# A change to a kernel

A Trainium2 kernel in raw Bass. Each change is traced through the code before it is run; then its result is given, and at the end why.

## The inputs

From the reference program:

~~~python
kernel_name = 'mk_adj_resnorm_d2_adj_r2_f175dc'
_drawn_inputs = setup_inputs
def setup_inputs(seed: int=0):
    np.random.seed(seed)
    _w = jnp.asarray
    def _rec_inputs():
        import jax
        import jax.numpy as jnp
        _gk = jax.random.key(seed)
        x = 7.22e-05 + 1 * jax.random.normal(jax.random.fold_in(_gk, 1), (4096, 256), jnp.float32)
        _w = (1.0 + jnp.arange(4096, dtype=jnp.float32)) ** (-0.5)
        _w = _w / _w.mean()
        _pij = jnp.clip(0.00195312 * _w[:, None] * _w[None, :], 0.0, 1.0)
        _a = jax.random.uniform(jax.random.fold_in(_gk, 2), (4096, 4096)) < _pij
        _a = jnp.logical_or(_a, jnp.eye(4096, dtype=bool))
        _af = _a.astype(jnp.float32)
        _af = _af * jax.random.uniform(jax.random.fold_in(_gk, 3), (4096, 4096), jnp.float32, 0.05, 1)
        adj = _af
        return (x, adj)
    x, adj = _rec_inputs()
    def _L0_gnn_setup():
        import jax, jax.numpy as jnp
        import numpy as np
        N, NFEAT, NHID = (8192, 256, 256)
        def _gc_layer(x, adj, W):
            support = adj @ x
            h = jnp.concatenate([x, support], axis=1)
            return h @ W
        key = jax.random.key(seed)
        k1, k2, k3, k4 = jax.random.split(key, 4)
        x = jax.random.normal(k1, (N, NFEAT), dtype=jnp.float32)
        adj = jax.random.uniform(k2, (N, N), dtype=jnp.float32)
        stdv1 = 1.0 / np.sqrt(NHID)
        W1 = jax.random.uniform(k3, (2 * NFEAT, NHID), dtype=jnp.float32, minval=-stdv1, maxval=stdv1)
        W2 = jax.random.uniform(k4, (2 * NHID, NHID), dtype=jnp.float32, minval=-stdv1, maxval=stdv1)
        return {'x': x, 'adj': adj, 'W1': W1, 'W2': W2}
    _L0_gnn_all = _L0_gnn_setup()
    _L0_gnn_in = {k: v for k, v in _L0_gnn_all.items() if k in ('W1', 'W2')}
    del _L0_gnn_all
    def _L1_gnn_setup():
        import jax, jax.numpy as jnp
        import numpy as np
        N = 4096
        D_IN = 256
        D_OUT = 256
        EDGE_P = 0.004
        def _xavier_uniform(key, fan_in, fan_out):
            bound = np.sqrt(6.0 / (fan_in + fan_out))
            return jax.random.uniform(key, (fan_in, fan_out), jnp.float32, -bound, bound)
        key = jax.random.key(seed)
        kx, ks, kw, ku = jax.random.split(key, 4)
        x = jax.random.normal(kx, (N, D_IN), dtype=jnp.float32)
        S = (jax.random.uniform(ks, (N, N), dtype=jnp.float32) < EDGE_P).astype(jnp.float32)
        W = _xavier_uniform(kw, D_IN, D_OUT)
        U = _xavier_uniform(ku, D_OUT, D_OUT)
        return {'x': x, 'S': S, 'W': W, 'U': U}
    _L1_gnn_all = _L1_gnn_setup()
    _L1_gnn_in = {k: v for k, v in _L1_gnn_all.items() if k in ('W', 'U')}
    del _L1_gnn_all
    return {'x': x, 'adj': adj, 'L0_gnn_W1': _L0_gnn_in['W1'], 'L0_gnn_W2': _L0_gnn_in['W2'], 'L1_gnn_W': _L1_gnn_in['W'], 'L1_gnn_U': _L1_gnn_in['U']}
def setup_inputs(seed=0):
    import zlib
    import numpy as np
    out = dict(_drawn_inputs(seed))
    spreads = {}
    factors = {}
    for name, (base, spread) in spreads.items():
        noise = np.random.default_rng([zlib.crc32(name.encode()), seed]).standard_normal(out[name].shape)
        drawn = base * np.exp(spread * noise) if base else spread * noise
        out[name] = jnp.asarray(drawn.astype(out[name].dtype))
    for name, factor in factors.items():
        out[name] = (out[name] * factor).astype(out[name].dtype)
    return out
~~~

## The kernel

This version passes the check below. Parts that the changes do not touch are left out, as marked.

~~~python
from contextlib import ExitStack
import concourse.bass as bass
from concourse import mybir
F32 = mybir.dt.float32
F32R = mybir.dt.float32r
BF16 = mybir.dt.bfloat16
ALU = mybir.AluOpType
ACT = mybir.ActivationFunctionType
AX = mybir.AxisListType
ds = bass.ds
P = 128
N = 4096
D = 256
FT = D // P
ROWS = 512
NB = N // ROWS
NT = N // P
TPB = ROWS // P
STEPS = 16
RAW = 4
CH = 512
NC = N // CH
HI, LO = 0, 1
EPS = 1e-5
BIG = 1e30
def is_static(v):
    return isinstance(v, int)
def convolution(nc, layer, keep, adjT, src_dram, x_rows, hT_dram, x1_dram):
# ... lines 29 to 31 left out
    W, WA, ident = keep["W"][layer], keep["WA"], keep["ident"]
    with ExitStack() as ctx:
        def sb(name, shape, dt):
            return ctx.enter_context(nc.sbuf_tensor(f"{name}{layer}", shape, dt))
        def ps(name):
            return ctx.enter_context(nc.psum_tensor(f"{name}{layer}", [P, 512], F32))
        def sem(name):
            return ctx.enter_context(nc.semaphore(f"{name}{layer}"))
        raw = sb("adj_raw", [P, RAW, 2 * ROWS], F32)
        adj = sb("adj_parts", [P, 2, 2, 2, ROWS], F32R)
# ... lines 42 to 52 left out
        proj_done, turn_done = sem("proj_done"), sem("turn_done")
# ... lines 54 to 64 left out
            y_ready, stats_ready, mv_ready = sem("y_ready"), sem("stats_ready"), sem("mv_ready")
            veps_ready, rstd_ready, x1_ready = sem("veps_ready"), sem("rstd_ready"), sem("x1_ready")
            x1T_hi, x1T_lo, att_done = sem("x1T_hi"), sem("x1T_lo"), sem("att_done")
        LAG = 1 if first else 2
        def walk(eng, step):
            for b in range(2):
                for j in range(STEPS):
                    step(b, j)
            with eng.Fori(2, NB) as b:
                for j in range(STEPS):
                    step(b, j)
            for b in range(NB, NB + LAG):
                for j in range(STEPS):
                    step(b, j)
        def live(b):
            return not is_static(b) or 0 <= b < NB
# ... lines 81 to 83 left out
            def step(b, j):
                e = b - 1
                if live(b):
                    g = STEPS * b + j
                    if not is_static(b) or g >= RAW:
                        sp.wait_ge(adj_lo, g - RAW + 1)
                    sp.dma_start(raw[:, j % RAW, :], adjT[ds(g, 1), :, :].rearrange("o p n -> (o p) n"))\
                        .then_inc(raw_in[j % RAW], 16)
                if not live(e):
                    return
                if j == 0:
                    if not is_static(e) or e >= 1:
                        sp.wait_ge(src_lo, e)
                    sp.dma_start(src_raw[:, :, :].rearrange("p f n -> p (f n)"),
                                 src_dram[ds(e, 1), :, :].rearrange("o p n -> (o p) n")).then_inc(src_in, 16)
                if not first and j in (1, 3, 5, 7):
                    k = j // 2
                    n = TPB * e + k
                    if not is_static(e) or n >= 2:
                        sp.wait_ge(y_ready, n - 1)
                    sp.dma_start(xn[:, k % 2, :], x_rows[ds(n, 1), :, :].rearrange("o p n -> (o p) n"))\
                        .then_inc(x_in[k % 2], 16)
            walk(sp, step)
        @block.gpsimd
        def _(pool):
            if first:
                return
            with pool.Fori(0, NB) as e:
                for k in range(TPB):
                    n = TPB * e + k
                    pool.wait_ge(veps_ready, n + 1)
                    nc.gpsimd.tensor_tensor(rstd[:, k % 2, :], veps[:, k % 2, :], keep["neg_half"][:, :],
                                            ALU.pow).then_inc(rstd_ready, 1)
        @block.scalar
        def _(act):
            def step(b, j):
# ... lines 120 to 151 left out
                if first:
# ... lines 153 to 163 left out
                    if j == 12:
                        for r in range(2):
                            act.wait_ge(turn_done, 2 * e + r + 1)
                            nc.scalar.activation(made[:, ds(TPB * e + 2 * r, 2), HI, :],
                                                 turnP[r][:, :].rearrange("p (t n) -> p t n", t=2),
                                                 ACT.Copy).then_inc(made_hi, 1)
                else:
                    if j in (7, 9, 11, 13):
# ... lines 172 to 176 left out
                    if j == 14:
                        act.wait_ge(turn_done, TPB * e + TPB)
                        if not is_static(e) or e >= 1:
                            act.wait_ge(outT_out, 16 * e)
                            act.wait_ge(x1T_lo, e)
                        for f in range(FT):
                            nc.scalar.activation(outT[:, f, :], turnP[f][:, :], ACT.Copy).then_inc(outT_ready, 1)
                        act.wait_ge(outT_ready, 2 * e + 2)
                        act.wait_ge(proj_done, TPB * e + TPB)
                        nc.scalar.activation(src[:, :, HI, :], outT[:, :, :], ACT.Copy).then_inc(x1T_hi, 1)
                        act.dma_start(hT_dram[ds(e, 1), :, :].rearrange("o p n -> (o p) n"),
                                      outT[:, :, :].rearrange("p f n -> p (f n)")).then_inc(outT_out, 16)
            walk(act, step)
            act.wait_ge(outT_out, 16 * NB)
            if not first:
                for s in range(2):
                    act.wait_ge(x1_out[s], 16 * NT // 2)
        @block.vector
        def _(dve):
            def low(out, value, high):
                return nc.vector.tensor_tensor(out, value, high, ALU.subtract)
            def step(b, j):
                e = b - 1
                if live(b):
                    g = STEPS * b + j
                    dve.wait_ge(adj_hi, g + 1)
                    low(adj[:, j % 2, LO, :, :], raw[:, j % RAW, :].rearrange("p (t n) -> p t n", t=2),
                        adj[:, j % 2, HI, :, :].bitcast(F32)).then_inc(adj_lo, 1)
                if not first and j == 2 and live(b - 2):
                    w = b - 2
                    for r in range(2):
                        dve.wait_ge(made_hi, 2 * w + r + 1)
                        low(made[:, ds(TPB * w + 2 * r, 2), LO, :],
                            projP[r][:, :].rearrange("p (t n) -> p t n", t=2),
                            made[:, ds(TPB * w + 2 * r, 2), HI, :].bitcast(F32)).then_inc(made_lo, 1)
                if not live(e):
                    return
                if j == 0:
                    for f in range(FT):
                        dve.wait_ge(agg_hi, 2 * e + f + 1)
                        low(agg[:, f, LO, :], aggP[f][:, :], agg[:, f, HI, :].bitcast(F32)).then_inc(agg_lo, 1)
                if j == 3:
                    dve.wait_ge(src_hi, e + 1)
                    low(src[:, :, LO, :], src_raw[:, :, :], src[:, :, HI, :].bitcast(F32)).then_inc(src_lo, 1)
                if first:
                    if j == 12:
                        for r in range(2):
                            dve.wait_ge(made_hi, 2 * e + r + 1)
                            low(made[:, ds(TPB * e + 2 * r, 2), LO, :],
                                turnP[r][:, :].rearrange("p (t n) -> p t n", t=2),
                                made[:, ds(TPB * e + 2 * r, 2), HI, :].bitcast(F32)).then_inc(made_lo, 1)
                    return
                if j in (5, 7, 9, 11):
                    k = (j - 5) // 2
                    n, s = TPB * e + k, k % 2
                    dve.wait_ge(proj_done, n + 1)
                    dve.wait_ge(x_in[s], 16 * (TPB // 2 * e + k // 2 + 1))
                    nc.vector.scalar_tensor_tensor(out=y[:, s, :], in0=projP[s][:, 0:D], scalar=0.0,
                                                   in1=xn[:, s, :], op0=ALU.max, op1=ALU.add).then_inc(y_ready, 1)
                    dve.wait_ge(y_ready, n + 1)
                    nc.vector.bn_stats(stats[:, s, :], y[:, s, :]).then_inc(stats_ready, 1)
                    dve.wait_ge(stats_ready, n + 1)
                    nc.vector.memset(tick[:, :], 0.0)
                    nc.vector.bn_aggr(mv[:, s, :], stats[:, s, :]).then_inc(mv_ready, 1)
                    dve.wait_ge(mv_ready, n + 1)
                    nc.vector.tensor_scalar_add(veps[:, s, :], mv[:, s, 1:2], EPS).then_inc(veps_ready, 1)
                if j in (6, 8, 10, 12):
                    k = (j - 6) // 2
                    n, s = TPB * e + k, k % 2
                    dve.wait_ge(rstd_ready, n + 1)
                    if not is_static(e) or n >= 2:
                        dve.wait_ge(x1_out[s], 16 * (TPB // 2 * e + k // 2))
                        dve.wait_ge(turn_done, n - 1)
                    nc.vector.tensor_scalar(x1[:, s, :], y[:, s, :], mv[:, s, 0:1], rstd[:, s, :],
                                            ALU.subtract, ALU.mult).then_inc(x1_ready, 1)
                if j == 15:
                    dve.wait_ge(x1T_hi, e + 1)
                    low(src[:, :, LO, :], outT[:, :, :], src[:, :, HI, :].bitcast(F32)).then_inc(x1T_lo, 1)
            walk(dve, step)
        @block.tensor
        def _(pe):
            def three(out, stat, mov, start, stop):
                nc.tensor.matmul(out, stat(HI), mov(HI), start=start, stop=False)
                nc.tensor.matmul(out, stat(HI), mov(LO), start=False, stop=False)
                return nc.tensor.matmul(out, stat(LO), mov(HI), start=False, stop=stop)
            def step(b, j):
                e = b - 1
                if live(b):
# ... lines 265 to 280 left out
                if first:
# ... lines 282 to 292 left out
                    if j == 10:
                        for r in range(2):
# ... lines 295 to 297 left out
                            for q in range(2):
                                for f in range(FT):
                                    i = 2 * r + q
                                    last = nc.tensor.transpose(turnP[r][:, q * D + f * P:q * D + (f + 1) * P],
                                                               outT[:, f, i * P:(i + 1) * P], ident[:, :])
                            last.then_inc(turn_done, 1)
                    return
                if j in (3, 5, 7, 9):
# ... lines 306 to 310 left out
                    if k >= 2:
                        pe.wait_ge(y_ready, n - 1)
                    elif not is_static(e) or e >= 1:
                        pe.wait_ge(made_lo, 2 * e - 1 + k)
# ... lines 315 to 319 left out
                if j in (6, 8, 10, 12):
# ... lines 321 to 325 left out
                    for f in range(FT):
                        last = nc.tensor.transpose(turnP[f][:, k * P:(k + 1) * P],
                                                   x1[:, k % 2, f * P:(f + 1) * P], ident[:, :])
                    last.then_inc(turn_done, 1)
                if j == 15:
                    pe.wait_ge(x1T_lo, e + 1)
                    pe.wait_ge(y_ready, TPB * e + TPB)
                    for r in range(2):
                        for q in range(2):
# ... lines 335 to 341 left out
def setup(nc, keep, x_nodes, w1, w2, wa, waT, uT, m_dram):
    with ExitStack() as ctx:
        def sb(name, shape, dt):
            return ctx.enter_context(nc.sbuf_tensor(name, shape, dt))
        def sem(name):
            return ctx.enter_context(nc.semaphore(name))
        XS = 4
        NX = NT // XS
# ... lines 350 to 354 left out
        zP = ctx.enter_context(nc.psum_tensor("zP", [P, FT, D], F32))
        mP = ctx.enter_context(nc.psum_tensor("mP", [P, FT, D], F32))
# ... lines 357 to 363 left out
        @block.sync
        def _(sp):
            for i in range(NX):
                sp.dma_start(x_raw[:, i, :, :], x_nodes[:, i * XS:(i + 1) * XS, :]).then_inc(x_in[i], 16)
        @block.gpsimd
        def _(pool):
            nc.gpsimd.memset(keep["ident"][:, :], 0.0).then_inc(zeroed, 1)
            nc.gpsimd.memset(keep["neg_half"][:, :], -0.5).then_inc(done, 1)
            pool.wait_ge(zeroed, 1)
            nc.gpsimd.affine_select(out=keep["ident"][:, :], in_=keep["ident"][:, :], compare_op=ALU.not_equal,
                                    fill=1.0, base=0, pattern=[[-1, P]], channel_multiplier=1).then_inc(done, 1)
        @block.scalar
        def _(act):
# ... lines 377 to 382 left out
            nc.scalar.activation(W1[:, :, HI, :], w_raw[:, 0:2, :, :].rearrange("p a f n -> p (a f) n"),
                                 ACT.Copy).then_inc(w_hi, 1)
            nc.scalar.activation(W2[:, :, HI, :], w_raw[:, 2:4, :, :].rearrange("p a f n -> p (a f) n"),
                                 ACT.Copy).then_inc(w_hi, 1)
            nc.scalar.activation(WA[:, :, HI, :], w_raw[:, 4, :, :], ACT.Copy).then_inc(w_hi, 1)
            for i in range(NX):
                act.wait_ge(x_in[i], 16)
                nc.scalar.activation(X[:, i * XS:(i + 1) * XS, HI, :], x_raw[:, i, :, :],
                                     ACT.Copy).then_inc(x_hi, 1)
            act.wait_ge(m_done, 1)
            nc.scalar.activation(m[:, :, :], mP[:, :, :], ACT.Copy).then_inc(m_ready, 1)
            act.wait_ge(m_ready, 1)
            act.dma_start(m_dram, m[:, :, :]).then_inc(m_out, 16)
            act.wait_ge(m_out, 16)
        @block.vector
        def _(dve):
            sub = ALU.subtract
            dve.wait_ge(z_done, 1)
            nc.vector.tensor_copy(z[:, :, :], zP[:, :, :]).then_inc(z_ready, 1)
            dve.wait_ge(w_hi, 3)
            for out, value in ((W1, w_raw[:, 0:2, :, :].rearrange("p a f n -> p (a f) n")),
# ... lines 404 to 426 left out
def attention(nc, keep, adj_dram, x1T_dram, x1_dram, m_dram, out):
    H, XT = keep["X"], keep["H"].rearrange("p t h n -> p (t h n)").rearrange("p (f h n) -> p f h n", f=FT, h=2)
    ident = keep["ident"]
    SLOTS = 16
    BODY = 16
    LAST = NT * NC
    with ExitStack() as ctx:
        def sb(name, shape, dt):
            return ctx.enter_context(nc.sbuf_tensor(name, shape, dt))
        def ps(name, shape=(P, 512)):
            return ctx.enter_context(nc.psum_tensor(name, list(shape), F32))
        def sem(name):
            return ctx.enter_context(nc.semaphore(name))
        adj = sb("adj", [P, SLOTS, CH], F32)
        pm = sb("pm", [P, NC, CH], F32)
        bias = sb("bias", [P, 2, CH], BF16)
        turned = sb("turned", [P, 2, 2, CH], F32R)
        M = sb("score_m", [P, FT, 2, D], F32R)
        strip = sb("strip", [P, (2 * NC - 1) * P], BF16)
        q = sb("q", [P, FT, 2, 2 * P], F32R)
        mx, sums = sb("mx", [P, 2, NC], F32), sb("sums", [P, 2, NC], F32)
        mrow, nmax = sb("mrow", [P, 2, 1], F32), sb("nmax", [P, 2, 1], F32)
        rsum, rinv = sb("rsum", [P, 2, 1], F32), sb("rinv", [P, 2, 1], F32)
        tick = sb("tick_att", [P, 1], F32)
        cross = sb("cross", [P, D], F32)
        both = sb("both", [P, D], F32)
# ... lines 453 to 457 left out
        scoreP = [ps(f"scoreP{i}") for i in range(4)]
        turnP = [ps("turn_att0"), ps("turn_att1")]
        accP = ps("accP")
        qP = ps("qP", (P, FT, 2 * P))
# ... lines 462 to 468 left out
        q_done, q_hi, q_lo = sem("q_done"), sem("q_hi"), sem("q_lo")
        diag_added, bias_ready = sem("diag_added"), sem("bias_ready")
        scores_done, masked, mrow_ready, nmax_ready = (sem(n) for n in
                                                       ("scores_done", "masked", "mrow_ready", "nmax_ready"))
        exp_done, weighted, turn_done = sem("exp_done"), sem("weighted"), sem("turn_att_done")
        turned_hi, turned_lo, av_done = sem("turned_hi"), sem("turned_lo"), sem("av_done")
        cross_ready, acc_read, rsum_ready, rinv_ready = (sem(n) for n in
                                                         ("cross_ready", "acc_read", "rsum_ready", "rinv_ready"))
        y_ready, stats_ready, mv_ready = sem("y_att_ready"), sem("stats_att_ready"), sem("mv_att_ready")
        veps_ready, rstd_ready, fin_ready = sem("veps_att_ready"), sem("rstd_att_ready"), sem("fin_ready")
        def walk(eng, step, tail=BODY + 1):
            for s in range(BODY):
                step(0, s)
            with eng.Fori(1, NT // 2 - 1) as k:
                for s in range(BODY):
                    step(k, s)
            for s in range(BODY + tail):
                step(NT // 2 - 1 + s // BODY, s % BODY)
        def live(k, s, back):
            return not is_static(k) or 0 <= BODY * k + s - back < LAST
        block = ctx.enter_context(nc.Block())
        @block.sync
        def _(sp):
            def adj_load(k, s8):
                w = SLOTS // 2 * k + s8
                sp.dma_start(adj[:, 2 * s8:2 * s8 + 2, :].rearrange("p c n -> p (c n)"),
                             adj_dram[ds(w, 1), :, :].rearrange("o p n -> (o p) n")).then_inc(adj_in[s8], 16)
            def x1_load(n, s):
                sp.dma_start(x1[:, s, :], x1_dram[ds(n, 1), :, :].rearrange("o p n -> (o p) n"))\
                    .then_inc(x1_in[s], 16)
            def stage(c):
                r = c % 4
                sp.dma_start(adj[:, 8 + 2 * r:10 + 2 * r, :], x1T_dram[c, :, :]
                             .rearrange("p (f n) -> p f n", f=FT)).then_inc(xt_in[r], 16)
            sp.dma_start(m_raw, m_dram).then_inc(m_in, 16)
            stage(0)
            stage(1)
# ... lines 506 to 509 left out
            for c in range(4, NC):
                sp.wait_ge(xt_lo, c - 3)
                stage(c)
            for n in range(2):
                x1_load(n, n)
            for s8 in range(4, 8):
                sp.wait_ge(xt_lo, s8 + 1)
                adj_load(0, s8)
            def store(n, s):
                sp.wait_ge(fin_ready, n + 1)
                sp.dma_start(out[ds(n, 1), :, :].rearrange("o p n -> (o p) n"), fin[:, s, :])\
                    .then_inc(out_sent[s], 16)
            with sp.Fori(1, NT // 2) as k:
                for s8 in range(8):
                    sp.wait_ge(weighted, 16 * k + 2 * s8 - 14)
                    adj_load(k, s8)
                    if s8 == 7:
                        for u in range(2):
                            store(2 * k - 2 + u, u)
                            sp.wait_ge(y_ready, 2 * k - 1 + u)
                            x1_load(2 * k + u, u)
            for n in (NT - 2, NT - 1):
                store(n, n % 2)
            for s in range(2):
                sp.wait_ge(out_sent[s], 16 * NT // 2)
        @block.gpsimd
        def _(pool):
            def diag(k, s, ahead):
                p, s = k + (s + ahead) // BODY, (s + ahead) % BODY
                u, c = s // NC, s % NC
                pool.wait_ge(adj_in[s // 2], 16 * (p + 1))
                col = s * CH + (p % 2) * (2 * P) + u * P
                off = (NC - 1 - c) * P + (p // 2) * P
                at = adj[:, :, :].rearrange("p c n -> p (c n)")[:, ds(col, P)]
                nc.gpsimd.tensor_tensor(at, at, strip[:, ds(off, P)], ALU.add).then_inc(diag_added, 1)
            def step(k, s):
                if live(k, s, 7):
                    t = BODY * k + s - 7
                    a = (s - 7) % BODY
                    pool.wait_ge(exp_done, t + 1)
                    nc.gpsimd.tensor_tensor(pm[:, a % NC, :], pm[:, a % NC, :], adj[:, a, :], ALU.mult)\
                        .then_inc(weighted, 1)
                if live(k, s, -4):
                    diag(k, s, 4)
                if s % NC == 3 and (not is_static(k) or 0 <= 2 * k + s // NC - 2 < NT):
                    n = 2 * k + s // NC - 2
                    r = s // NC
                    pool.wait_ge(veps_ready, n + 1)
                    nc.gpsimd.tensor_tensor(rstd[:, r, :], veps[:, r, :], keep["neg_half"][:, :], ALU.pow)\
                        .then_inc(rstd_ready, 1)
            nc.gpsimd.memset(strip[:, :], 0.0).then_inc(zeroed, 1)
            pool.wait_ge(zeroed, 1)
            mid = strip[:, (NC - 1) * P:NC * P]
# ... lines 563 to 568 left out
        @block.scalar
        def _(act):
            def xt_high(c):
                act.wait_ge(xt_in[c % 4], 16 * (c // 4 + 1))
                nc.scalar.activation(XT[:, :, HI, c * CH:(c + 1) * CH],
                                     adj[:, 8 + 2 * (c % 4):10 + 2 * (c % 4), :], ACT.Copy).then_inc(xt_hi, 1)
            def q_high(pair):
                act.wait_ge(q_done, pair + 1)
                nc.scalar.activation(q[:, :, HI, :], qP[:, :, :], ACT.Copy).then_inc(q_hi, 1)
            def step(k, s):
                if is_static(k) and k == 0 and s + 2 < NC:
                    xt_high(s + 2)
                if s == 15 and (not is_static(k) or k + 1 < NT // 2):
                    act.wait_ge(scores_done, BODY * k + BODY)
                    q_high(k + 1)
                if live(k, s, 7):
                    t, a = BODY * k + s - 7, (s - 7) % BODY
                    u, c = a // NC, a % NC
                    if c == 0:
                        m = 2 * k + (s - 7) // NC
                        act.wait_ge(nmax_ready, m + 1)
                    nc.scalar.activation(pm[:, c, :], pm[:, c, :], ACT.Exp, bias=nmax[:, u, :],
                                         accum_out=sums[:, u, c:c + 1]).then_inc(exp_done, 1)
                if live(k, s, 8):
                    t, c = BODY * k + s - 8, s % NC
                    act.wait_ge(turn_done, t + 1)
                    if not is_static(k) or t >= 2:
                        act.wait_ge(av_done, t - 1)
                    nc.scalar.activation(turned[:, c % 2, HI, :], turnP[c % 2][:, :], ACT.Copy)\
                        .then_inc(turned_hi, 1)
                if s % NC == 1 and (not is_static(k) or 0 <= 2 * k + s // NC - 2 < NT):
                    n = 2 * k + s // NC - 2
                    act.wait_ge(av_done, NC * n + NC)
                    if not is_static(k) or n >= 1:
                        act.wait_ge(acc_read, n)
                    nc.scalar.activation(cross[:, :], accP[:, D:2 * D], ACT.Copy).then_inc(cross_ready, 1)
            act.wait_ge(m_in, 16)
            nc.scalar.activation(M[:, :, HI, :], m_raw, ACT.Copy).then_inc(m_hi, 1)
            xt_high(0)
            q_high(0)
            xt_high(1)
            walk(act, step)
        @block.vector
        def _(dve):
            def low(out, value, high):
                return nc.vector.tensor_tensor(out, value, high, ALU.subtract)
            def xt_low(c):
                dve.wait_ge(xt_hi, c + 1)
                low(XT[:, :, LO, c * CH:(c + 1) * CH], adj[:, 8 + 2 * (c % 4):10 + 2 * (c % 4), :],
                    XT[:, :, HI, c * CH:(c + 1) * CH].bitcast(F32)).then_inc(xt_lo, 1)
            def q_low(pair):
                dve.wait_ge(q_hi, pair + 1)
                low(q[:, :, LO, :], qP[:, :, :], q[:, :, HI, :].bitcast(F32)).then_inc(q_lo, 1)
            def mask_bias(k, s, ahead):
                t, a = BODY * k + s + ahead, (s + ahead) % BODY
                if not is_static(k) or t >= 2:
                    dve.wait_ge(masked, t - 1)
                dve.wait_ge(diag_added, t + 1)
                nc.vector.tensor_scalar(bias[:, a % 2, :], adj[:, a, :], 0.0, -BIG, ALU.is_le, ALU.mult)\
                    .then_inc(bias_ready, 1)
            def step(k, s):
                if is_static(k) and k == 0 and s + 2 < NC:
                    xt_low(s + 2)
                if live(k, s, -1):
                    mask_bias(k, s, 1)
                if live(k, s, 0):
                    t, u, c = BODY * k + s, s // NC, s % NC
                    dve.wait_ge(scores_done, t + 1)
                    dve.wait_ge(bias_ready, t + 1)
                    if is_static(k) and t == 0:
                        dve.wait_ge(m_lo, 1)
                    if not is_static(k) or t >= NC:
                        dve.wait_ge(turn_done, t - NC + 1)
                    if not is_static(k) or t >= 1:
                        dve.wait_ge(masked, t)
                    nc.vector.memset(tick[:, :], 0.0)
                    nc.vector.tensor_tensor_reduce(out=pm[:, c, :], in0=scoreP[s % 4][:, :], in1=bias[:, s % 2, :],
                                                   scale=1.0, scalar=-2.0 * BIG, op0=ALU.add, op1=ALU.max,
                                                   accum_out=mx[:, u, c:c + 1]).then_inc(masked, 1)
                    if c == NC - 1:
                        m = 2 * k + u
                        dve.wait_ge(masked, t + 1)
                        nc.vector.reduce_max(mrow[:, u, :], mx[:, u, :], AX.X).then_inc(mrow_ready, 1)
                        dve.wait_ge(mrow_ready, m + 1)
                        nc.vector.tensor_scalar_mul(nmax[:, u, :], mrow[:, u, :], -1.0).then_inc(nmax_ready, 1)
                if s == 15 and (not is_static(k) or k + 1 < NT // 2):
                    q_low(k + 1)
                if live(k, s, 8):
                    t, c = BODY * k + s - 8, s % NC
                    dve.wait_ge(turned_hi, t + 1)
                    low(turned[:, c % 2, LO, :], turnP[c % 2][:, :], turned[:, c % 2, HI, :].bitcast(F32))\
                        .then_inc(turned_lo, 1)
                if s % NC == 1 and (not is_static(k) or 0 <= 2 * k + s // NC - 2 < NT):
                    n, r = 2 * k + s // NC - 2, s // NC
                    dve.wait_ge(cross_ready, n + 1)
                    nc.vector.tensor_tensor(both[:, :], accP[:, 0:D], cross[:, :], ALU.add).then_inc(acc_read, 1)
                    nc.vector.reduce_sum(rsum[:, r, :], sums[:, r, :], AX.X).then_inc(rsum_ready, 1)
                    dve.wait_ge(rsum_ready, n + 1)
                    nc.vector.reciprocal(rinv[:, r, :], rsum[:, r, :]).then_inc(rinv_ready, 1)
                    dve.wait_ge(rinv_ready, n + 1)
                    dve.wait_ge(acc_read, n + 1)
                    dve.wait_ge(x1_in[r], 16 * k)
                    nc.vector.scalar_tensor_tensor(out=y[:, :], in0=both[:, :], scalar=rinv[:, r, :],
                                                   in1=x1[:, r, :], op0=ALU.mult, op1=ALU.add).then_inc(y_ready, 1)
                    dve.wait_ge(y_ready, n + 1)
                    nc.vector.bn_stats(stats[:, r, :], y[:, :]).then_inc(stats_ready, 1)
                    dve.wait_ge(stats_ready, n + 1)
                    nc.vector.memset(tick[:, :], 0.0)
                    nc.vector.bn_aggr(mv[:, r, :], stats[:, r, :]).then_inc(mv_ready, 1)
                    dve.wait_ge(mv_ready, n + 1)
                    nc.vector.tensor_scalar_add(veps[:, r, :], mv[:, r, 1:2], EPS).then_inc(veps_ready, 1)
                if s % NC == 5 and (not is_static(k) or 0 <= 2 * k + s // NC - 2 < NT):
                    n, r = 2 * k + s // NC - 2, s // NC
                    dve.wait_ge(rstd_ready, n + 1)
                    if not is_static(k) or n >= 2:
                        dve.wait_ge(out_sent[r], 16 * (k - 1))
                    nc.vector.tensor_scalar(fin[:, r, :], y[:, :], mv[:, r, 0:1], rstd[:, r, :],
                                            ALU.subtract, ALU.mult).then_inc(fin_ready, 1)
            dve.wait_ge(m_hi, 1)
            low(M[:, :, LO, :], m_raw, M[:, :, HI, :].bitcast(F32)).then_inc(m_lo, 1)
            xt_low(0)
            q_low(0)
            xt_low(1)
            mask_bias(0, 0, 0)
            walk(dve, step)
        @block.tensor
        def _(pe):
            def three(out, stat, mov, start, stop):
                nc.tensor.matmul(out, stat(HI), mov(HI), start=start, stop=False)
                nc.tensor.matmul(out, stat(HI), mov(LO), start=False, stop=False)
                return nc.tensor.matmul(out, stat(LO), mov(HI), start=False, stop=stop)
            def q_pair(pair):
                for o in range(FT):
                    for f in range(FT):
                        last = three(qP[:, o, :], lambda h: M[:, f, h, o * P:(o + 1) * P],
                                     lambda h: XT[:, f, h, ds(2 * P * pair, 2 * P)], f == 0, f == FT - 1)
                last.then_inc(q_done, 1)
            def step(k, s):
                if live(k, s, 0):
                    t, u, c = BODY * k + s, s // NC, s % NC
                    if s == 0:
                        pe.wait_ge(q_lo, k + 1)
                    if is_static(k) and k == 0 and s < NC:
                        pe.wait_ge(xt_lo, s + 1)
                    if not is_static(k) or t >= 4:
                        pe.wait_ge(masked, t - 3)
                    for f in range(FT):
                        last = three(scoreP[s % 4][:, :], lambda h: q[:, f, h, u * P:(u + 1) * P],
                                     lambda h: XT[:, f, h, c * CH:(c + 1) * CH], f == 0, f == FT - 1)
                    last.then_inc(scores_done, 1)
                if s == 13 and (not is_static(k) or k + 1 < NT // 2):
                    pe.wait_ge(q_lo, k + 1)
                    q_pair(k + 1)
                if live(k, s, 8):
                    t, c = BODY * k + s - 8, s % NC
                    pe.wait_ge(weighted, t + 1)
                    if not is_static(k) or t >= 2:
                        pe.wait_ge(turned_lo, t - 1)
                    for i in range(CH // P):
                        last = nc.tensor.transpose(turnP[c % 2][:, i * P:(i + 1) * P],
                                                   pm[:, c, i * P:(i + 1) * P], ident[:, :])
                    last.then_inc(turn_done, 1)
                if live(k, s, 9):
                    t, c = BODY * k + s - 9, (s - 9) % NC
                    pe.wait_ge(turned_lo, t + 1)
                    if c == 0:
                        m = 2 * k + (s - 9) // NC
                        if not is_static(k) or m >= 1:
                            pe.wait_ge(acc_read, m)
                    for i in range(CH // P):
                        j = c * (CH // P) + i
                        at = slice(i * P, (i + 1) * P)
                        nc.tensor.matmul(accP[:, :], turned[:, c % 2, HI, at],
                                         H[:, j, :, :].rearrange("p h n -> p (h n)"),
                                         start=j == 0, stop=False)
                        last = nc.tensor.matmul(accP[:, 0:D], turned[:, c % 2, LO, at], H[:, j, HI, :],
                                                start=False, stop=j == NT - 1)
                    last.then_inc(av_done, 1)
            pe.wait_ge(m_lo, 1)
            pe.wait_ge(xt_lo, 1)
            q_pair(0)
            walk(pe, step)
def build(nc, x_nodes, x_rows, xT, adjT, adjN, w1, w2, wa, waT, uT, out):
    h1T = nc.dram_tensor("h1T", (NB, P, FT * ROWS), F32, kind="Internal").ap()
    x1T = nc.dram_tensor("x1T", (NB, P, FT * ROWS), F32, kind="Internal").ap()
    x1 = nc.dram_tensor("x1d", (NT, P, D), F32, kind="Internal").ap()
    m = nc.dram_tensor("md", (P, FT, D), F32, kind="Internal").ap()
    with ExitStack() as ctx:
        def sb(where, name, shape, dt):
            return where.enter_context(nc.sbuf_tensor(name, shape, dt))
# ... lines 759 to 761 left out
            "ident": sb(ctx, "ident", [P, P], F32),
# ... lines 763 to 773 left out
def kernel(x, adj, L0_gnn_W1, L0_gnn_W2, L1_gnn_W, L1_gnn_U):
# ... lines 775 to 777 left out
    x, adj = np.asarray(x), np.asarray(adj)
# ... lines 779 to 794 left out
    args = [nc.dram_tensor(n, a.shape, mybir.dt.from_np(a.dtype), kind="ExternalInput").ap()
            for n, a in arrays.items()]
    out = nc.dram_tensor("out", (NT, P, D), F32, kind="ExternalOutput").ap()
# ... lines 798 to 801 left out
~~~

## The check

Each version is built for the chip and then run in the instruction-level simulator with its race detector on. The run must end, and the outputs must be finite and agree with the reference within bounds. A version can fail by a data race, a semaphore race, a deadlock, NaN or inf, wrong values, a read of memory that it has not written, or a refusal by the build. The simulator fills memory that was never written with NaN and refuses most reads of bytes that still belong to an earlier tile.

## Change 1, to the kernel above

~~~diff
--- before.py
+++ after.py
@@ -438,7 +438,7 @@
         def sem(name):
             return ctx.enter_context(nc.semaphore(name))
         adj = sb("adj", [P, SLOTS, CH], F32)
-        pm = sb("pm", [P, NC, CH], F32)
+        pm = sb("pm", [P, NC + 1, CH], F32)
         bias = sb("bias", [P, 2, CH], BF16)
         turned = sb("turned", [P, 2, 2, CH], F32R)
         M = sb("score_m", [P, FT, 2, D], F32R)
@@ -476,7 +476,9 @@
                                                          ("cross_ready", "acc_read", "rsum_ready", "rinv_ready"))
         y_ready, stats_ready, mv_ready = sem("y_att_ready"), sem("stats_att_ready"), sem("mv_att_ready")
         veps_ready, rstd_ready, fin_ready = sem("veps_att_ready"), sem("rstd_att_ready"), sem("fin_ready")
-        def walk(eng, step, tail=BODY + 1):
+        def slot(a):
+            return NC if a == 2 * NC - 1 else a % NC
+        def walk(eng, step, tail=BODY + 2):
             for s in range(BODY):
                 step(0, s)
             with eng.Fori(1, NT // 2 - 1) as k:
@@ -519,17 +521,24 @@
                 sp.wait_ge(fin_ready, n + 1)
                 sp.dma_start(out[ds(n, 1), :, :].rearrange("o p n -> (o p) n"), fin[:, s, :])\
                     .then_inc(out_sent[s], 16)
-            with sp.Fori(1, NT // 2) as k:
+            def turnover(n, u):
+                store(n, u)
+                sp.wait_ge(y_ready, n + 1)
+                x1_load(n + 2, u)
+            def pair(k):
                 for s8 in range(8):
                     sp.wait_ge(weighted, 16 * k + 2 * s8 - 14)
                     adj_load(k, s8)
+                    if s8 == 3 and (not is_static(k) or k >= 2):
+                        turnover(2 * k - 3, 1)
                     if s8 == 7:
-                        for u in range(2):
-                            store(2 * k - 2 + u, u)
-                            sp.wait_ge(y_ready, 2 * k - 1 + u)
-                            x1_load(2 * k + u, u)
-            for n in (NT - 2, NT - 1):
-                store(n, n % 2)
+                        turnover(2 * k - 2, 0)
+            pair(1)
+            with sp.Fori(2, NT // 2) as k:
+                pair(k)
+            turnover(NT - 3, 1)
+            store(NT - 2, 0)
+            store(NT - 1, 1)
             for s in range(2):
                 sp.wait_ge(out_sent[s], 16 * NT // 2)
         @block.gpsimd
@@ -543,15 +552,15 @@
                 at = adj[:, :, :].rearrange("p c n -> p (c n)")[:, ds(col, P)]
                 nc.gpsimd.tensor_tensor(at, at, strip[:, ds(off, P)], ALU.add).then_inc(diag_added, 1)
             def step(k, s):
-                if live(k, s, 7):
-                    t = BODY * k + s - 7
-                    a = (s - 7) % BODY
+                if live(k, s, 8):
+                    t = BODY * k + s - 8
+                    a = (s - 8) % BODY
                     pool.wait_ge(exp_done, t + 1)
-                    nc.gpsimd.tensor_tensor(pm[:, a % NC, :], pm[:, a % NC, :], adj[:, a, :], ALU.mult)\
+                    nc.gpsimd.tensor_tensor(pm[:, slot(a), :], pm[:, slot(a), :], adj[:, a, :], ALU.mult)\
                         .then_inc(weighted, 1)
                 if live(k, s, -4):
                     diag(k, s, 4)
-                if s % NC == 3 and (not is_static(k) or 0 <= 2 * k + s // NC - 2 < NT):
+                if s % NC == 4 and (not is_static(k) or 0 <= 2 * k + s // NC - 2 < NT):
                     n = 2 * k + s // NC - 2
                     r = s // NC
                     pool.wait_ge(veps_ready, n + 1)
@@ -572,31 +581,35 @@
                 act.wait_ge(xt_in[c % 4], 16 * (c // 4 + 1))
                 nc.scalar.activation(XT[:, :, HI, c * CH:(c + 1) * CH],
                                      adj[:, 8 + 2 * (c % 4):10 + 2 * (c % 4), :], ACT.Copy).then_inc(xt_hi, 1)
-            def q_high(pair):
+            def q_high(pair, u):
                 act.wait_ge(q_done, pair + 1)
-                nc.scalar.activation(q[:, :, HI, :], qP[:, :, :], ACT.Copy).then_inc(q_hi, 1)
+                at = slice(u * P, (u + 1) * P)
+                nc.scalar.activation(q[:, :, HI, at], qP[:, :, at], ACT.Copy).then_inc(q_hi, 1)
             def step(k, s):
                 if is_static(k) and k == 0 and s + 2 < NC:
                     xt_high(s + 2)
-                if s == 15 and (not is_static(k) or k + 1 < NT // 2):
-                    act.wait_ge(scores_done, BODY * k + BODY)
-                    q_high(k + 1)
-                if live(k, s, 7):
-                    t, a = BODY * k + s - 7, (s - 7) % BODY
+                if s == 12 and (not is_static(k) or k + 1 < NT // 2):
+                    act.wait_ge(scores_done, BODY * k + NC)
+                    q_high(k + 1, 0)
+                if s == 1 and (not is_static(k) or 1 <= k < NT // 2):
+                    act.wait_ge(scores_done, BODY * k)
+                    q_high(k, 1)
+                if live(k, s, 8):
+                    t, a = BODY * k + s - 8, (s - 8) % BODY
                     u, c = a // NC, a % NC
                     if c == 0:
-                        m = 2 * k + (s - 7) // NC
+                        m = 2 * k + (s - 8) // NC
                         act.wait_ge(nmax_ready, m + 1)
-                    nc.scalar.activation(pm[:, c, :], pm[:, c, :], ACT.Exp, bias=nmax[:, u, :],
+                    nc.scalar.activation(pm[:, slot(a), :], pm[:, slot(a), :], ACT.Exp, bias=nmax[:, u, :],
                                          accum_out=sums[:, u, c:c + 1]).then_inc(exp_done, 1)
-                if live(k, s, 8):
-                    t, c = BODY * k + s - 8, s % NC
+                if live(k, s, 9):
+                    t, c = BODY * k + s - 9, (s - 9) % NC
                     act.wait_ge(turn_done, t + 1)
                     if not is_static(k) or t >= 2:
                         act.wait_ge(av_done, t - 1)
                     nc.scalar.activation(turned[:, c % 2, HI, :], turnP[c % 2][:, :], ACT.Copy)\
                         .then_inc(turned_hi, 1)
-                if s % NC == 1 and (not is_static(k) or 0 <= 2 * k + s // NC - 2 < NT):
+                if s % NC == 2 and (not is_static(k) or 0 <= 2 * k + s // NC - 2 < NT):
                     n = 2 * k + s // NC - 2
                     act.wait_ge(av_done, NC * n + NC)
                     if not is_static(k) or n >= 1:
@@ -605,7 +618,8 @@
             act.wait_ge(m_in, 16)
             nc.scalar.activation(M[:, :, HI, :], m_raw, ACT.Copy).then_inc(m_hi, 1)
             xt_high(0)
-            q_high(0)
+            q_high(0, 0)
+            q_high(0, 1)
             xt_high(1)
             walk(act, step)
         @block.vector
@@ -616,9 +630,10 @@
                 dve.wait_ge(xt_hi, c + 1)
                 low(XT[:, :, LO, c * CH:(c + 1) * CH], adj[:, 8 + 2 * (c % 4):10 + 2 * (c % 4), :],
                     XT[:, :, HI, c * CH:(c + 1) * CH].bitcast(F32)).then_inc(xt_lo, 1)
-            def q_low(pair):
-                dve.wait_ge(q_hi, pair + 1)
-                low(q[:, :, LO, :], qP[:, :, :], q[:, :, HI, :].bitcast(F32)).then_inc(q_lo, 1)
+            def q_low(pair, u):
+                dve.wait_ge(q_hi, 2 if is_static(pair) and pair == 0 else 2 * pair + u + 1)
+                at = slice(u * P, (u + 1) * P)
+                low(q[:, :, LO, at], qP[:, :, at], q[:, :, HI, at].bitcast(F32)).then_inc(q_lo, 1)
             def mask_bias(k, s, ahead):
                 t, a = BODY * k + s + ahead, (s + ahead) % BODY
                 if not is_static(k) or t >= 2:
@@ -637,12 +652,13 @@
                     dve.wait_ge(bias_ready, t + 1)
                     if is_static(k) and t == 0:
                         dve.wait_ge(m_lo, 1)
-                    if not is_static(k) or t >= NC:
-                        dve.wait_ge(turn_done, t - NC + 1)
+                    back = 2 * NC if c == NC - 1 else NC
+                    if not is_static(k) or t >= back:
+                        dve.wait_ge(turn_done, t - back + 1)
                     if not is_static(k) or t >= 1:
                         dve.wait_ge(masked, t)
                     nc.vector.memset(tick[:, :], 0.0)
-                    nc.vector.tensor_tensor_reduce(out=pm[:, c, :], in0=scoreP[s % 4][:, :], in1=bias[:, s % 2, :],
+                    nc.vector.tensor_tensor_reduce(out=pm[:, slot(s), :], in0=scoreP[s % 4][:, :], in1=bias[:, s % 2, :],
                                                    scale=1.0, scalar=-2.0 * BIG, op0=ALU.add, op1=ALU.max,
                                                    accum_out=mx[:, u, c:c + 1]).then_inc(masked, 1)
                     if c == NC - 1:
@@ -651,14 +667,16 @@
                         nc.vector.reduce_max(mrow[:, u, :], mx[:, u, :], AX.X).then_inc(mrow_ready, 1)
                         dve.wait_ge(mrow_ready, m + 1)
                         nc.vector.tensor_scalar_mul(nmax[:, u, :], mrow[:, u, :], -1.0).then_inc(nmax_ready, 1)
-                if s == 15 and (not is_static(k) or k + 1 < NT // 2):
-                    q_low(k + 1)
-                if live(k, s, 8):
-                    t, c = BODY * k + s - 8, s % NC
+                if s == 12 and (not is_static(k) or k + 1 < NT // 2):
+                    q_low(k + 1, 0)
+                if s == 1 and (not is_static(k) or 1 <= k < NT // 2):
+                    q_low(k, 1)
+                if live(k, s, 9):
+                    t, c = BODY * k + s - 9, (s - 9) % NC
                     dve.wait_ge(turned_hi, t + 1)
                     low(turned[:, c % 2, LO, :], turnP[c % 2][:, :], turned[:, c % 2, HI, :].bitcast(F32))\
                         .then_inc(turned_lo, 1)
-                if s % NC == 1 and (not is_static(k) or 0 <= 2 * k + s // NC - 2 < NT):
+                if s % NC == 2 and (not is_static(k) or 0 <= 2 * k + s // NC - 2 < NT):
                     n, r = 2 * k + s // NC - 2, s // NC
                     dve.wait_ge(cross_ready, n + 1)
                     nc.vector.tensor_tensor(both[:, :], accP[:, 0:D], cross[:, :], ALU.add).then_inc(acc_read, 1)
@@ -677,7 +695,7 @@
                     nc.vector.bn_aggr(mv[:, r, :], stats[:, r, :]).then_inc(mv_ready, 1)
                     dve.wait_ge(mv_ready, n + 1)
                     nc.vector.tensor_scalar_add(veps[:, r, :], mv[:, r, 1:2], EPS).then_inc(veps_ready, 1)
-                if s % NC == 5 and (not is_static(k) or 0 <= 2 * k + s // NC - 2 < NT):
+                if s % NC == 6 and (not is_static(k) or 0 <= 2 * k + s // NC - 2 < NT):
                     n, r = 2 * k + s // NC - 2, s // NC
                     dve.wait_ge(rstd_ready, n + 1)
                     if not is_static(k) or n >= 2:
@@ -687,7 +705,8 @@
             dve.wait_ge(m_hi, 1)
             low(M[:, :, LO, :], m_raw, M[:, :, HI, :].bitcast(F32)).then_inc(m_lo, 1)
             xt_low(0)
-            q_low(0)
+            q_low(0, 0)
+            q_low(0, 1)
             xt_low(1)
             mask_bias(0, 0, 0)
             walk(dve, step)
@@ -706,8 +725,8 @@
             def step(k, s):
                 if live(k, s, 0):
                     t, u, c = BODY * k + s, s // NC, s % NC
-                    if s == 0:
-                        pe.wait_ge(q_lo, k + 1)
+                    if s == 0 or s == NC:
+                        pe.wait_ge(q_lo, 2 * k + u + 1)
                     if is_static(k) and k == 0 and s < NC:
                         pe.wait_ge(xt_lo, s + 1)
                     if not is_static(k) or t >= 4:
@@ -716,23 +735,24 @@
                         last = three(scoreP[s % 4][:, :], lambda h: q[:, f, h, u * P:(u + 1) * P],
                                      lambda h: XT[:, f, h, c * CH:(c + 1) * CH], f == 0, f == FT - 1)
                     last.then_inc(scores_done, 1)
-                if s == 13 and (not is_static(k) or k + 1 < NT // 2):
-                    pe.wait_ge(q_lo, k + 1)
+                if s == 10 and (not is_static(k) or k + 1 < NT // 2):
+                    pe.wait_ge(q_lo, 2 * k + 2)
                     q_pair(k + 1)
-                if live(k, s, 8):
-                    t, c = BODY * k + s - 8, s % NC
+                if live(k, s, 9):
+                    t, a = BODY * k + s - 9, (s - 9) % BODY
+                    c = a % NC
                     pe.wait_ge(weighted, t + 1)
                     if not is_static(k) or t >= 2:
                         pe.wait_ge(turned_lo, t - 1)
                     for i in range(CH // P):
                         last = nc.tensor.transpose(turnP[c % 2][:, i * P:(i + 1) * P],
-                                                   pm[:, c, i * P:(i + 1) * P], ident[:, :])
+                                                   pm[:, slot(a), i * P:(i + 1) * P], ident[:, :])
                     last.then_inc(turn_done, 1)
-                if live(k, s, 9):
-                    t, c = BODY * k + s - 9, (s - 9) % NC
+                if live(k, s, 10):
+                    t, c = BODY * k + s - 10, (s - 10) % NC
                     pe.wait_ge(turned_lo, t + 1)
                     if c == 0:
-                        m = 2 * k + (s - 9) // NC
+                        m = 2 * k + (s - 10) // NC
                         if not is_static(k) or m >= 1:
                             pe.wait_ge(acc_read, m)
                     for i in range(CH // P):
~~~

### Trace

1. Diff hunks, in order.
 - `pm` grows from 8 to 9 chunks: 2 KiB more per partition.
 - `slot(a)` maps 15 to 8 and any other `a` to `a % 8`; the `walk` tail becomes `BODY + 2`.
 - sync: `turnover` and `pair` move the store and `x1` reload of odd rows to `s8 == 3` of the next pair; pair 1 is peeled.
 - gpsimd: the weighting lag goes from 7 to 8, with `slot(a)`; the `pow` goes from `s % NC` 3 to 4.
 - scalar: `q_high` is split by half `u`, at s = 12 and at s = 1 of the next pair; exp lag 7 to 8; `turned` HI lag 8 to 9; `cross` at 1 to 2.
 - scalar prologue: two `q_high` calls.
 - vector: `q_low` is split the same way; the `turn_done` wait gets `back` 16 for c = 7, otherwise 8; `turned` LO lag 8 to 9; the row tail 1 to 2; `fin` 5 to 6; prologue.
 - tensor: `q_lo` waits at s = 0 and 8; `q_pair` at s = 10; transpose lag 8 to 9; `accP` matmul lag 9 to 10.

2. `pm` slots. Items a = 0..6 and 8..14 share slots 0..6, so reuse comes after 8 items. Slot 7 is used by a = 7 only and slot 8 by a = 15 only, so reuse comes after 16. The writer waits `dve.wait_ge(turn_done, t - back + 1)`: `back` = 16 for c = 7 covers item t-16, and 8 covers item t-8. Exp, weighting and transpose all use `slot(a)` of the same item. No index exceeds 8, so addressing is consistent.

3. The q halves. `q_hi` reaches 2 in the prologue, then 3 for (1,0) and 4 for (1,1). `q_low(pair, u)` waits `2 * pair + u + 1`, which matches; for pair 0 both halves wait for 2. Overwriting half 0 of q at s = 12 waits `scores_done` 16k+8, so the first eight score groups of the pair are done. Half 1 at (k,1) waits for 16k. `q_pair(k + 1)` waits `q_lo` 2k+2, so both readers of `qP` have finished.

4. `qP` is [P, 2, 256] F32, 2 KiB, one bank, and the Trainium skill's PSUM page says two engines on one bank and quadrant collide even when both read. Can ScalarE's `q_high(k,1)` meet VectorE's `q_low(k,0)`? Scalar at step (k,0) waits `turn_done` for item 16k-9, that is 16k-8. The tensor queue transposes that item at step (k,0), after `pe.wait_ge(q_lo, 2 * k + u + 1)` = 2k+1. That count includes `q_low(k,0)`. The transitive chain orders the reads.

5. sync. `pair(1)` is static and skips `turnover(-1, 1)`. In pair k = 2, s8 = 3 stores row 1 and loads row 3 after `y_ready` 2. Row 3 is consumed at k = 2, s = 10, waiting `x1_in[1]` 32: the first load gives 16 and this one 32. The epilogue's `turnover(NT - 3, 1)` loads row 31. Counts agree.

6. Pipeline by global step T = 16k + s, for ordinary steps. Vector at T masks item T and, for c other than 7, waits for the transpose of T-8. The tensor queue now transposes item T-9 at its step T, so the transpose of T-8 comes at tensor step T+1. Vector step T therefore needs the transpose part of tensor step T+1. Before the change it needed the transpose part of tensor step T. This is a shift of one, so any tensor wait on vector step T that stands before step T+1's transposes is dangerous.

7. Tensor waits on vector, one by one.
 - Scores at step T+1 wait `masked` T-2, from vector step T-3: harmless.
 - Transposes at T+1 wait `turned_lo` T-9, which is item T-10, vector step T-1: harmless.
 - The `accP` matmul at step T, item T-10, waits `turned_lo` T-9, again vector step T-1: harmless.
 - `q_lo` at s = 0 and 8 comes from vector steps (k-1,12) and (k,1): harmless.
 - The remaining one is `pe.wait_ge(acc_read, m)` at c = 0.

8. `acc_read` at the first trip where it applies. At k = 0, s = 10, item 0 has m = 0, and the static test `m >= 1` drops the wait. At k = 1, s = 2 (T = 18), the item is 16 + 2 - 10 = 8, c = 0, m = 2 + (2-10)//8 = 1. The loop variable is not static, so tensor waits `acc_read` >= 1 before it issues step T = 19.
 The only increment is vector's `nc.vector.tensor_tensor(both...).then_inc(acc_read, 1)`, under `s % NC == 2`. Count 1 is row n = 2*1 + 0 - 2 = 0, at vector step (1,2), T = 18. Earlier s = 2 and s = 10 at k = 0 give n = -2 and -1 and are skipped.

9. Does vector reach that tail at T = 18? In the step body `if live(k, s, 0)` comes first. There t = 18, c = 2, `back` = 8, so the wait is `turn_done` >= 11. `turn_done` rises by one per item, so item 10 must have been transposed. Tensor transposes item 10 at step 10 + 9 = 19. Up to and including step 18 it has transposed items 0..9, so `turn_done` stands at 10.
 Tensor step 18 does the transposes of item 9 and then stops at `acc_read` >= 1. Vector step 18 stops at `turn_done` >= 11. Each needs the other, with a single in-order stream on each side. The wait cannot be met by any other engine.

10. Checking against the old numbers, so that the arithmetic is not an artefact. Before, the row tail stood at s = 1, T = 17. Vector waited `turn_done` >= 17-7 = 10, item 9, which tensor transposed at step 17, ahead of the same step's `accP` wait. So the tail ran and `acc_read` arrived. After the change the tail and `accP` group move by one along with the transpose lag, while the 8-slot reuse distance for c = 2 stays. The ninth slot relieves only c = 7, not c = 2.

11. Anything earlier? Through T = 17 the ordinary chain runs: exp of item 8 at scalar step 16 needs `nmax_ready` 2 from vector step 15. Vector step 15 has c = 7 and `back` 16, so its `turn_done` wait is skipped at k = 0 (t < 16). Vector step 16 waits `turn_done` 9, item 8, tensor step 17, which runs. The race checks in steps 2 to 5 found nothing before this point. The 2 KiB growth cannot be totalled, since `H` and `X` are allocated in left-out lines of `build`.

12. Forecast: the `acc_read` / `turn_done` cycle at k = 1, s = 2 is certain on every schedule, being fixed by program order and counts. No other fault was found to precede it. The run should stop in the attention phase with VectorE and TensorE waiting on each other, and the other engines behind them.

Verdict before the run: it deadlocks (chance of passing: 3 in 100).

### Result

The version deadlocked.

~~~text
DeadlockException: Deadlock detected!
simulate(): machine quiescent with 34 timeline(s) still parked — deadlock:
  core 0 I-3753: parked on SemWait { wait: SyncWait { sync_type: semaphore, id: 203, ant_name: Some("weighted"), wait_mode: sem_ge_imm, wait_value: Some(14), wait_reg: None }, receive_overhead_ns: 0 }
  core 0 I-4045: parked on SemWait { wait: SyncWait { sync_type: semaphore, id: 202, ant_name: Some("exp_done"), wait_mode: sem_ge_reg, wait_value: None, wait_reg: Some("Pool_tmp_4042") }, receive_overhead_ns: 35 }
  core 0 I-4437: parked on SemWait { wait: SyncWait { sync_type: semaphore, id: 204, ant_name: Some("turn_att_done"), wait_mode: sem_ge_reg, wait_value: None, wait_reg: Some("Activation_tmp_4434") }, receive_overhead_ns: 4 }
  core 0 I-4888: parked on SemWait { wait: SyncWait { sync_type: semaphore, id: 204, ant_name: Some("turn_att_done"), wait_mode: sem_ge_reg, wait_value: None, wait_reg: Some("DVE_tmp_4885") }, receive_overhead_ns: 11 }
  core 0 I-5741: parked on SemWait { wait: SyncWait { sync_type: semaphore, id: 209, ant_name: Some("acc_read"), wait_mode: sem_ge_reg, wait_value: None, wait_reg: Some("PE_tmp_5738") }, receive_overhead_ns: 29 }
[cut]
~~~

## Trying a fix

Steps 8 and 9 found it: TensorE's I-5741 is parked on `acc_read`, VectorE's I-4888 on `turn_att_done`; both thresholds sit in registers. SP's `weighted` 14, Pool's `exp_done` and Activation's `turn_att_done` follow. The tail, moved to `s % NC == 2`, must precede the ninth-step mask.

~~~diff
--- before.py
+++ after.py
@@ -677,5 +677,5 @@
                     low(turned[:, c % 2, LO, :], turnP[c % 2][:, :], turned[:, c % 2, HI, :].bitcast(F32))\
                         .then_inc(turned_lo, 1)
-                if s % NC == 2 and (not is_static(k) or 0 <= 2 * k + s // NC - 2 < NT):
+                if s % NC == 1 and (not is_static(k) or 0 <= 2 * k + s // NC - 2 < NT):
                     n, r = 2 * k + s // NC - 2, s // NC
                     dve.wait_ge(cross_ready, n + 1)
~~~

At T = 17 the mask needs item 9's transpose, tensor step 18, ahead of its `acc_read` wait. The tail then needs `cross` at scalar step 18, whose `av_done` 8 comes from tensor step 17. So `acc_read` arrives before vector step 18. Row numbers and `x1_in` counts stay, since s = 1 and 2 share `s // NC`. The rest of the lag change stays; a race after T = 18, hidden by the stop, is the remaining risk. Chance of passing: 88 in 100.

The patched version passed the check.

The run confirms that the tail at vector step (k, 1) ends the cycle; the patched version was not run on a chip. The patch cures the fault and gives up the tail's one-step delay on VectorE; the rest of the lag change stays. In the cause, "the ninth-step mask" is wrong: the mask that the tail has to precede stands at T = 18, k = 1, s = 2.

## Why change 1 failed

The rule is program order against semaphore counts, from the code: an increment that another engine waits for must not stand behind a wait which that engine can meet only later in its own order. Before the change, TensorE transposed item 9 at step 17, ahead of that step's `accP` wait, so VectorE's wait for 10 passed and the tail ran.

A chip would hang too: the Trainium skill's page on hangs names unsatisfiable semaphore waits as a cause (not run).

The trace in hindsight. The forecast was right. Step 9 decided it; steps 8 and 10 supply the matching trip and the old order, and recount correctly. One slip, in step 7: "The remaining one is" `acc_read` skips `pe.wait_ge(q_lo, 2 * k + 2)` at s = 10, which is met from vector step (k, 1) or, at k = 0, from the prologue, and the `xt_lo` waits of k = 0, which are met from vector step s - 2 or the prologue; all are harmless. The deadlocked run could not test the race arguments of steps 2 to 5 for trips after the stop; the patched version ran through those trips and passed with the race detector on. Step 11 rightly left the space total open, since `build` is partly left out; the run got past allocation.

To carry over. When one stage of a software pipeline is delayed by a step while its buffer keeps the same reuse distance, recount whether the writer's slot wait now stands before an increment that the delayed stage's engine must receive first.
